# A change to a kernel

A Trainium2 kernel in raw Bass for eight cores. Each change is traced through the code before it is run; then its result is given, and at the end why.

## The inputs

From the reference program:

~~~python
kernel_name = 'mk_macaron_d1_jaxref_1024_f2a6c1'
def setup_inputs(seed: int = 0):
    np.random.seed(seed)
    _w = jnp.asarray
    def _L0_attn_setup():
        import jax, jax.numpy as jnp
        import numpy as np
        DIM = 1024
        HEADS = 16
        KDIM = DIM // 2
        VDIM = DIM
        DK = KDIM // HEADS
        DV = VDIM // HEADS
        LOW = 16
        NORMALIZER = 16.0
        EPS = 1e-05
        B, T = (2, 4096)
        def _gla_scan(q, k, v, gk):
            scale = DK ** (-0.5)
            def step(h, inp):
                qt, kt, vt, gt = inp
                h = h * jnp.exp(gt)[..., None] + kt[..., None] * vt[..., None, :]
                ot = jnp.einsum('bhk,bhkv->bhv', qt * scale, h)
                return (h, ot)
            h0 = jnp.zeros((q.shape[0], HEADS, DK, DV), q.dtype)
            xs = tuple((jnp.moveaxis(a, 1, 0) for a in (q, k, v, gk)))
            _, o = jax.lax.scan(step, h0, xs)
            return jnp.moveaxis(o, 0, 1)
        key = jax.random.key(seed)
        ks = jax.random.split(key, 9)
        def lin(k, sh, fan_in):
            return jax.random.normal(k, sh, jnp.float32) * fan_in ** (-0.5)
        return {'x': jax.random.normal(ks[0], (B, T, DIM), jnp.float32), 'Wq': lin(ks[1], (DIM, KDIM), DIM), 'Wk': lin(ks[2], (DIM, KDIM), DIM), 'Wv': lin(ks[3], (DIM, VDIM), DIM), 'Wgk1': lin(ks[4], (DIM, LOW), DIM), 'Wgk2': lin(ks[5], (LOW, KDIM), LOW), 'bgk2': jnp.zeros((KDIM,), jnp.float32), 'Wg': lin(ks[6], (DIM, VDIM), DIM), 'gnw': jnp.ones((DV,), jnp.float32), 'Wo': lin(ks[7], (VDIM, DIM), VDIM)}
    _L0_attn_in = _L0_attn_setup()
    def _L0_ffn_setup():
        import jax, jax.numpy as jnp
        import numpy as np
        INT8_MAX = 127.0
        def _absmax_scale(x, axes):
            amax = jnp.max(jnp.abs(x), axis=axes, keepdims=True)
            return jnp.maximum(amax, 1e-12) / INT8_MAX
        key = jax.random.key(seed)
        k1, k2 = jax.random.split(key)
        lhs = jax.random.normal(k1, (4, 8192, 1024), dtype=jnp.float32)
        rhs = jax.random.normal(k2, (1024, 1024), dtype=jnp.float32)
        return {'lhs': lhs, 'rhs': rhs}
    _L0_ffn_in = _L0_ffn_setup()
    _d = {
        "L0_attn_x": _L0_attn_in["x"],
        "L0_attn_Wq": _L0_attn_in["Wq"],
        "L0_attn_Wk": _L0_attn_in["Wk"],
        "L0_attn_Wv": _L0_attn_in["Wv"],
        "L0_attn_Wgk1": _L0_attn_in["Wgk1"],
        "L0_attn_Wgk2": _L0_attn_in["Wgk2"],
        "L0_attn_bgk2": _L0_attn_in["bgk2"],
        "L0_attn_Wg": _L0_attn_in["Wg"],
        "L0_attn_gnw": _L0_attn_in["gnw"],
        "L0_attn_Wo": _L0_attn_in["Wo"],
        "L0_ffn_rhs": _L0_ffn_in["rhs"],
    }
    _x0 = _d["L0_attn_x"]
    _d["L0_attn_x"] = jax.random.normal(jax.random.fold_in(jax.random.key(seed), 1), (1, 16384, 1024), dtype=_x0.dtype)
    del _x0
    return _d
~~~

## The kernel

This version passes the check below. Parts that the changes do not touch are left out, as marked.

~~~python
import contextlib
import numpy as np
import concourse.bass as bass
import concourse.mybir as mybir
from concourse.bass_utils import run_bass_kernel_spmd
F32 = mybir.dt.float32
BF16 = mybir.dt.bfloat16
I32 = mybir.dt.int32
AF = mybir.ActivationFunctionType
ALU = mybir.AluOpType
AX = mybir.AxisListType
D = 1024
H = 16
DK = 32
DV = 64
KD = 512
LOW = 16
EPS = 1e-5
SCALE = DK ** -0.5
NORM = 16.0
ROUND = 12582912.0
GMIN = -40.0
class Signal:
    def __init__(self, sem, keys):
        self.sem = sem
# ... lines 26 to 30 left out
def build_program(ntm=16, ntp=6):
    NP, NM = ntp // 2, ntm // 2
    NR = NP + NM
# ... lines 34 to 37 left out
    wk_d = nc.dram_tensor("wk", [D, KD], F32, kind="ExternalInput")
    wv_d = nc.dram_tensor("wv", [D, D], F32, kind="ExternalInput")
    wgk1_d = nc.dram_tensor("wgk1", [D, LOW], F32, kind="ExternalInput")
    wgk2_d = nc.dram_tensor("wgk2", [LOW, KD], F32, kind="ExternalInput")
    bgk2_d = nc.dram_tensor("bgk2", [KD], F32, kind="ExternalInput")
    wg_d = nc.dram_tensor("wg", [D, D], F32, kind="ExternalInput")
    gnw_d = nc.dram_tensor("gnw", [DV], F32, kind="ExternalInput")
    wo_d = nc.dram_tensor("wo", [D, D], F32, kind="ExternalInput")
    wf_d = nc.dram_tensor("wf", [D, D], F32, kind="ExternalInput")
    x2_d = nc.dram_tensor("x2s", [ntm * 128, D], F32)
    o_d = nc.dram_tensor("os", [ntm * 128, 2 * D], BF16)
# ... lines 49 to 51 left out
    sb = lambda name, cols, dt=F32: ctx.enter_context(nc.sbuf_tensor(name, [128, cols], dt))
    sem = lambda name: ctx.enter_context(nc.semaphore(name))
    WF = sb("WF", 8 * D, BF16)
    WQ = sb("WQ", 2 * 8 * KD, BF16)
    WK = sb("WK", 2 * 8 * KD, BF16)
    WV = sb("WV", 2 * 8 * D, BF16)
    WG = sb("WG", 2 * 8 * D, BF16)
    WG1 = sb("WG1", 8 * 2 * LOW, BF16)
    WG2 = sb("WG2", KD)
    BG = sb("BG", 4)
    GNP = sb("GNP", 1)
    ABC = sb("ABC", D)
# ... lines 64 to 70 stand in the diff
    SCR = sb("SCR", D)
    T1 = sb("T1", D, BF16)
    UQT = sb("UQT", 2 * D, BF16)
    UTH = sb("UTH", 8 * 256, BF16)
    UTL = sb("UTL", 8 * 256, BF16)
    ZS = sb("ZS", 256)
    BC = sb("BC", 4 * 256)
    EP = sb("EP", 4 * 256)
    QT = sb("QT", 4 * 256)
    KT = sb("KT", 4 * 256)
    KHN = sb("KHN", KD)
    VS = sb("VS", 2 * D)
    AM = sb("AM", 16 * 128)
    HS = sb("HS", 4 * DV)
    HBD = sb("HBD", 4 * 128)
    GS = sb("GS", 8 * 256)
    GT = sb("GT", 512)
    R0 = sb("R0", D)
    OFS = sb("OFS", 2 * D, BF16)
    BN = sb("BN", 24)
# ... lines 91 to 104 stand in the diff
    fronts = [(n, il) for n in range(NR) for il in range(2)]
    main = [(r, il) for r in range(NP, NR) for il in range(2)]
    halves = lambda keys: [k + (h,) for k in keys for h in range(2)]
    rounds = [(r,) for r in range(NR)]
    mains = [(r,) for r in range(NP, NR)]
    units = [(r, u) for r in range(NP, NR) for u in range(4)]
    tiles = [(t,) for t in range(ntm)]
    S = {}
    def signal(name, keys):
        S[name] = Signal(sem(name), keys)
    for nm in ("t_uq", "t_u", "v_t1", "v_x2", "v_var2", "v_u", "v_ul", "a_uq", "a_istd2", "a_uh"):
        signal(nm, fronts)
    for nm in ("t_tk", "t_s", "v_h", "a_khn"):
        signal(nm, fronts[:-1])
    for nm in ("t_f1", "v_f1", "t_v", "a_v"):
        signal(nm, halves(fronts))
    for nm in ("t_z", "t_gk", "a_z", "a_abs", "a_l", "a_ep", "a_em", "v_m", "v_bc", "v_var", "a_istd"):
        signal(nm, rounds)
    for nm in ("t_q", "v_qt"):
        signal(nm, halves(mains))
    for nm in ("t_k", "v_kt"):
        signal(nm, halves(rounds))
# ... lines 127 to 157 stand in the diff
    def done(ins, name, *key):
        s = S[name]
        s.passed += 1
        assert s.when[key] == s.passed, (name, key)
        ins.then_inc(s.sem, 1)
    def is_main(r):
        return r >= NP
    def state_bank(r, il):
        return 3 if il == 0 else (4 if is_main(r) else 7)
    unit_bank, unit_free, unit_ends = {}, {}, []
    def plan_unit(key, end):
        unit_bank[key] = len(unit_ends) % 2
        unit_free[key] = unit_ends[-2] if len(unit_ends) > 1 else None
        unit_ends.append(end)
    def plan_f1(n, il):
        for h in range(2):
            plan_unit(("f", n, il, h), ("v_f1", n, il, h))
    def plan_v(r, il, h):
        plan_unit(("v", r, il, h), ("a_v", r, il, h))
# ... lines 177 to 183 stand in the diff
            for h in range(2):
# ... lines 185 to 197 left out
    for t in range(ntm):
# ... lines 199 to 235 stand in the diff
                ins = e.matmul(ps, UQT[:, il * D + dt * 128:il * D + (dt + 1) * 128],
                               WF[:, dt * D + h * 512:dt * D + (h + 1) * 512], start=(dt == 0), stop=(dt == 7))
            done(ins, "t_f1", n, il, h)
# ... lines 239 to 260 stand in the diff
            for dt in range(8):
                c = lo * 8 * D + dt * D + h * 512
# ... lines 263 to 273 stand in the diff
                    dt = 4 * c + g
                    ins = e.matmul(bank(5)[g * 32:(g + 1) * 32, 0:256], WG1[:, dt * 32:(dt + 1) * 32],
                                   x[:, dt * 256:(dt + 1) * 256], start=(x is UTH and c == 0),
                                   stop=(x is UTL and c == 1), tile_position=(0, g * 32))
        done(ins, "t_z", r)
    def pe_gk(e, r):
        e.wait_ge(*at("a_z", r))
        if r > 0:
            e.wait_ge(*at("v_h", r - 1, 1))
# ... lines 283 to 286 left out
    def pe_qk(e, nm, w, r, u):
        ps = unit(e, nm, r, u)
        if nm == "k" and r == 0 and u == 0:
            e.wait_ge(*at("g_wk", 7))
        if nm == "q" and r == NP and u == 0:
            e.wait_ge(*at("g_lo", "wq", 7))
        for m in range(2):
            mc = 2 * u + m
            n = 0
            for lo, x in ((0, UTH), (0, UTL), (1, UTH)):
                for dt in range(8):
                    c = lo * 8 * KD + dt * KD + mc * 128
                    ins = e.matmul(ps[:, m * 256:(m + 1) * 256], w[:, c:c + 128], x[:, dt * 256:(dt + 1) * 256],
# ... lines 300 to 306 stand in the diff
            e.wait_ge(*at("g_lo", "wg", 7))
        for m in range(2):
            j = (2 * (u % 2) + m) * 2 + pr
            n = 0
            for lo, x in ((0, UTH), (0, UTL), (1, UTH)):
                for dt in range(8):
                    c = lo * 8 * D + dt * D + j * 128
# ... lines 314 to 326 stand in the diff
        done(ins, "t_tk", r, il)
    def pe_s(e, r, il):
# ... lines 329 to 331 left out
        if not is_main(r):
            if r > 0 and il == 0:
                e.wait_ge(*at("v_h", r - 1, 0))
        else:
            if il == 0 and r == NP:
                e.wait_ge(*at("v_h", r - 1, 1))
            if il == 1 and r + 1 < NR:
                e.wait_ge(*at("v_ul", r + 1, 0))
        for mc in range(4):
            for hh in range(4):
                h = mc * 4 + hh
                ins = e.matmul(bank(b)[hh * 32:(hh + 1) * 32, mc * DV:(mc + 1) * DV],
                               KHN[:, h * 32:(h + 1) * 32], VS[:, il * D + h * DV:il * D + (h + 1) * DV],
                               start=True, stop=True, tile_position=(0, hh * 32))
        done(ins, "t_s", r, il)
    def pe_a(e, r, il):
        e.wait_ge(*at("v_qt", r, 1))
# ... lines 349 to 355 stand in the diff
                cols = slice(mc * 256 + il * 128, mc * 256 + (il + 1) * 128)
                ins = e.matmul(bank(4 + hh)[:, mc * 128:(mc + 1) * 128], KT[rows, cols], QT[rows, cols],
                               start=True, stop=True, tile_position=(hh * 32, 0))
        done(ins, "t_a", r, il)
    def pe_o(e, r, il):
        e.wait_ge(*at("v_am", r, il))
        e.wait_ge(*at("a_v", r, il, 1))
        if il == 0:
            if r + 1 < NR:
                e.wait_ge(*at("a_khn", r, 1))
# ... lines 366 to 372 stand in the diff
                    h = mc * 4 + hh
                    e.matmul(bank(2 + pr)[par * 64:(par + 1) * 64, mc * 128:(mc + 1) * 128],
                             VS[:, il * D + h * DV:il * D + (h + 1) * DV],
# ... lines 376 to 378 left out
        for mc in range(4):
            for pr in range(2):
                rows = slice(pr * 64, (pr + 1) * 64)
                ins = e.matmul(bank(2 + pr)[:, mc * 128:(mc + 1) * 128], HBD[rows, mc * 128:(mc + 1) * 128],
                               QT[rows, mc * 256 + il * 128:mc * 256 + (il + 1) * 128],
                               start=False, stop=(mc == 3), tile_position=(pr * 64, 0), skip_group_check=True)
        done(ins, "t_o", r, il)
    def pe_ms(e, r, il):
        if il == 0:
# ... lines 388 to 406 stand in the diff
                for j in range(8):
                    b = xo + (j % 2) * 512 + (j // 2) * 128
# ... lines 409 to 417 stand in the diff
        done(ins, "t_uqb", t)
# ... lines 419 to 425 stand in the diff
            done(ins, "t_f2", t, h)
# ... lines 427 to 443 stand in the diff
            pe_v(e, r, 1, 1)
            if not is_main(r):
                pe_uq(e, r + 1, 0)
# ... lines 447 to 474 left out
            if more:
                pe_tk(e, r, 1)
# ... lines 477 to 491 stand in the diff
            if t <= ntm:
# ... lines 493 to 497 left out
    def dve_setup(e):
        e.memset(HS[:, :], 0.0)
        e.memset(KHN[:, 0:128], 1.0)
# ... lines 501 to 558 stand in the diff
        e.bn_stats(BN[:, il * 12:il * 12 + 6], src[:, 0:512])
        e.bn_stats(BN[:, il * 12 + 6:il * 12 + 12], src[:, 512:1024])
        e.drain()
        return e.bn_aggr(MV[:, 2 * il:2 * il + 2], BN[:, il * 12:il * 12 + 12])
    def dve_stats(e, n):
        for il in range(2):
            dst = (YB, SCR)[il]
# ... lines 566 to 585 left out
        for il in range(2):
            y = (YB, SCR)[il]
            e.tensor_scalar(y[:, :], y[:, :], AA[:, il:il + 1], ROUND, ALU.mult, op1=ALU.add)
    def dve_magic(e, n, il):
        if il == 1:
            e.wait_ge(*at("t_uq", n, 0))
        elif n > 0:
            e.wait_ge(*at("t_uq", n - 1, 1))
        e.drain()
        done(e.tensor_scalar(T1[:, :], (YB, SCR)[il][:, :], -ROUND, None, ALU.add), "v_t1", n, il)
# ... lines 596 to 602 stand in the diff
        ins = e.scalar_tensor_tensor(row(il), R0[:, :], SL[:, il:il + 1], row(il), ALU.mult, ALU.add)
# ... lines 604 to 611 left out
    def dve_ul(e, n, il):
        e.wait_ge(*at("a_uh", n, il))
        cols = lambda u: u[:, :].rearrange("p (c x) -> p c x", x=256)[:, :, il * 128:(il + 1) * 128]
        ps = PS[2 + il][:, :].rearrange("p (c x) -> p c x", x=128)
        done(e.tensor_tensor(cols(UTL), ps, cols(UTH), ALU.subtract), "v_ul", n, il)
# ... lines 617 to 650 left out
    def dve_h(e, r, il):
# ... lines 652 to 657 left out
        hs = HS[:, :].rearrange("p (c x) -> p c x", x=DV)
        last = EP[:, :].rearrange("p (c x) -> p c x", x=256)[:, :, il * 128 + 127:il * 128 + 128]
        done(e.tensor_tensor(hs, hs, last.broadcast_to([128, 4, DV]), ALU.mult), "v_h", r, il)
# ... lines 661 to 664 left out
    def dve_gs(e, r, u):
# ... lines 666 to 688 stand in the diff
            ps = bank(h) if t % 2 == 0 else bank(6 + h)
            done(e.tensor_tensor(x[:, c], x[:, c], ps, ALU.add), "v_x3", t, h)
# ... lines 691 to 718 left out
            done(e.tensor_tensor(R0[:, c], bank(2 + h), ABC[:, c], ALU.mult), "v_f2", t, h)
        e.drain()
        done(e.scalar_tensor_tensor(x, R0[:, :], STB[:, 8 + t % 4:9 + t % 4], x, ALU.mult, ALU.add), "v_y", t)
    def vector_body(e):
        dve_setup(e)
        for il in range(2):
            dve_apply(e, 0, il)
        for il in range(2):
# ... lines 727 to 737 stand in the diff
                dve_magic(e, r + 1, 0)
            if r > NP:
# ... lines 740 to 771 left out
            dve_gs(e, r, 1)
# ... lines 773 to 787 stand in the diff
            if t < ntm:
# ... lines 789 to 791 left out
    def act_istd(e, n):
        e.wait_ge(*at("v_var", n))
        e.activation(LNV, MV[:, 1:4:2], AF.Ln, bias=EPS)
        e.drain()
        done(e.activation(IST, LNV, AF.Exp, scale=-0.5), "a_istd", n)
# ... lines 797 to 801 left out
    def act_uq(e, n, il):
        e.wait_ge(*at("t_uq", n, il))
        done(e.copy(UQT[:, il * D:(il + 1) * D], bank(6 + il).bitcast(BF16)), "a_uq", n, il)
    def act_uh(e, n, il):
        e.wait_ge(*at("t_u", n, il))
        done(e.copy(UTH[:, :].rearrange("p (c x) -> p c x", x=256)[:, :, il * 128:(il + 1) * 128],
                    PS[2 + il][:, :].rearrange("p (c x) -> p c x", x=128)), "a_uh", n, il)
# ... lines 809 to 845 left out
    def act_sq(e, r, il):
# ... lines 847 to 849 left out
        e.drain()
# ... lines 851 to 864 stand in the diff
        n = (r - NP) * 2 + il
        e.wait_ge(*((d_o, 16 * n) if n > 0 else (d_gwo, 32 * 8)))
        done(e.copy(OFS[:, 0:D], R0[:, :]), "a_ofh", r, il)
    def act_istdb(e, t):
        e.wait_ge(*at("v_varb", t))
        i = t % 2
        e.activation(STB[:, 4 + i:5 + i], MV[:, 2 * i + 1:2 * i + 2], AF.Ln, bias=EPS)
        e.drain()
        done(e.activation(STB[:, 2 + i:3 + i], STB[:, 4 + i:5 + i], AF.Exp, scale=-0.5), "a_istdb", t)
# ... lines 874 to 907 stand in the diff
            act_uh(e, 0, il)
        for r in range(NR):
            more = r + 1 < NR
            act_v(e, r, 0, 0)
            if r > NP:
# ... lines 913 to 918 stand in the diff
                act_ofh(e, r - 1, 1)
            act_v(e, r, 1, 0)
# ... lines 921 to 943 left out
            act_g(e, r, 2)
# ... lines 945 to 959 stand in the diff
                act_istdb(e, t)
            if t <= ntm:
                act_uqb(e, t - 1)
    def gpsimd_body(e):
        e.iota(ST[:, 1:2].bitcast(I32), [[0, 1]], channel_multiplier=1)
# ... lines 965 to 979 stand in the diff
            w, c = todo[i]
            ncol = KD if w == "wq" else D
            if i >= 4:
                e.wait_ge(*at("g_lo", *todo[i - 4]))
            e.dma_start(STG[i % 4][:, 0:ncol], dram[w][c * 128:(c + 1) * 128, :]).then_inc(d_gst[i % 4], 16)
        for i in range(3):
            load(i)
        for i, (w, c) in enumerate(todo):
# ... lines 988 to 998 left out
            else:
                dst = WQ if w == "wq" else WG
# ... lines 1001 to 1009 left out
        for r in range(NP - 1, NR):
            for il in range(2):
                if (r, il) == (NP - 1, 0) or (r, il) == (NR - 1, 1):
                    continue
                e.wait_ge(*at("v_h", r, il))
                if is_main(r):
                    e.wait_ge(*at("t_o", r, il))
                src = HS[:, :].rearrange("p (c x) -> p c x", x=DV)
                dst = HBD[:, :].rearrange("p (c y x) -> p c y x", y=2, x=DV)
# ... lines 1019 to 1021 left out
    def x_load(e, n, il):
        if n > 0:
            e.wait_ge(*at("v_u", n - 1, il))
            if is_main(n - 1):
                e.wait_ge(d_x2[il], 16 * (n - NP))
        e.dma_start(row(il), x_d[(2 * n + il) * 128:(2 * n + il + 1) * 128, :]).then_inc(d_x[il], 16)
    def x_spill(e, n, il):
        t = (n - NP) * 2 + il
        e.wait_ge(*at("v_x2", n, il))
        e.dma_start(x2_d[t * 128:(t + 1) * 128, :], row(il)).then_inc(d_x2[il], 16)
    def o_store(e, r, il):
# ... lines 1033 to 1058 stand in the diff
                    x_spill(e, n, il)
            if n + 1 < NR:
# ... lines 1061 to 1065 left out
        e.wait_ge(*at("t_v", NR - 1, 1, 1))
        e.wait_ge(d_gwo, 32 * 8)
        for c in range(8):
            e.dma_start(WV[:, c * D:(c + 1) * D], woh_d[c * 128:(c + 1) * 128, :]).then_inc(d_wo, 16)
# ... lines 1070 to 1083 stand in the diff
        block.tensor(tensor_body)
# ... lines 1085 to 1092 left out
def kernel(L0_attn_x, L0_attn_Wq, L0_attn_Wk, L0_attn_Wv, L0_attn_Wgk1,
# ... lines 1094 to 1102 left out
    ws = {
# ... lines 1104 to 1107 left out
    ws = {k: np.ascontiguousarray(np.asarray(v, dtype=np.float32))
          for k, v in ws.items()}
# ... lines 1110 to 1116 left out
~~~

## The check

Each version is built for the chip and then run in the instruction-level simulator with its race detector on. The run must end, and the outputs must be finite and agree with the reference within bounds. A version can fail by a data race, a semaphore race, a deadlock, NaN or inf, wrong values, a read of memory that it has not written, or a refusal by the build. The simulator fills memory that was never written with NaN and refuses most reads of bytes that still belong to an earlier tile.

## Change 1, to the kernel above

~~~diff
--- before.py
+++ after.py
@@ -64,7 +64,8 @@
     IDF = sb("IDF", 128)
     IDB = sb("IDB", 128, BF16)
     MASK = sb("MASK", 128, BF16)
-    ONESB = sb("ONESB", 128)
+    MEAN = sb("MEAN", 32)
+    BACK = sb("BACK", 128)
     PAR = sb("PAR", 2)
     XS = sb("XS", 2 * D)
     YB = sb("YB", D)
@@ -91,14 +92,16 @@
     MV = sb("MV", 4)
     ST = sb("ST", 16)
     STB = sb("STB", 16)
+    AMC = sb("AMC", 64)
     AMX8, RS8, SL8 = sb("AMX8", 8), sb("RS8", 8), sb("SL8", 8)
     PS = [ctx.enter_context(nc.psum_tensor(f"PS{i}", [128, 1024], F32)) for i in range(4)]
     def bank(i, n=1):
         return PS[i // 2][:, (i % 2) * 512:(i % 2 + n) * 512]
     WFS = WG[:, :].bitcast(F32)
-    WKS = WQ[:, :].bitcast(F32)
     STG = [AM[:, 0:D], AM[:, D:2 * D], GS[:, 0:D], GS[:, D:2 * D]]
-    ABX, DG = KT, QT
+    WVS = STG + [WQ[:, c * 2 * D:(c + 1) * 2 * D].bitcast(F32) for c in range(4)]
+    WKS = [STG[c // 2][:, (c % 2) * KD:(c % 2 + 1) * KD] for c in range(8)]
+    DG, DGS = QT, VS
     W1S = BC[:, 0:8 * LOW]
     OT = [WQ[:, i * 2 * D:(i + 1) * 2 * D] for i in range(4)]
     X2 = [WK[:, i * 2 * D:(i + 1) * 2 * D].bitcast(F32) for i in range(4)]
@@ -127,31 +130,38 @@
     for nm in ("t_a", "t_o", "v_am", "a_ofh", "v_ofl"):
         signal(nm, main)
     signal("g_hbd", [(NP - 1, 1)] + main[:-1])
-    for nm in ("a_sq", "t_ms", "a_ms", "a_rs", "v_of"):
+    for nm in ("a_sq", "a_rb", "v_or", "v_of"):
         signal(nm, halves(main))
+    for nm in ("t_ms", "a_rs", "t_rb"):
+        signal(nm, main)
     for nm in ("t_g", "a_g", "v_gc", "a_sg"):
         signal(nm, units)
     for nm in ("t_wo", "v_x3", "t_f2", "v_f2"):
         signal(nm, halves(tiles))
     for nm in ("v_varb", "a_istdb", "v_t1b", "t_uqb", "a_uqb", "v_y"):
         signal(nm, tiles)
-    for nm in ("g_const", "v_const", "t_abt", "v_dg", "t_bc", "a_rsb", "v_wf"):
+    for nm in ("g_const", "v_const", "v_w1", "v_sl", "v_dg", "t_rsb", "a_dgs", "t_abc", "a_abc"):
         signal(nm, [()])
     chunks8 = [(c,) for c in range(8)]
-    for nm in ("a_wvh", "v_wvl", "g_wkh", "g_wk", "v_wfm"):
+    A_ROUND = (0, 2, 4, 6)
+    for nm in ("a_wvh", "g_wvl", "g_wkh", "g_wk", "v_wfm"):
         signal(nm, chunks8)
+    signal("t_wft", chunks8)
+    signal("v_wft", chunks8)
+    signal("a_wfm", [(c,) for c in A_ROUND])
+    signal("a_wfr", [(c,) for c in A_ROUND])
+    signal("v_wfr", [(c,) for c in range(8) if c not in A_ROUND])
     signal("g_hi", [(w, c) for w in ("wq", "wg", "wo") for c in range(8)])
     signal("g_lo", [(w, c) for w in ("wq", "wg", "wo") for c in range(8)])
     signal("g_sc", chunks8)
-    signal("a_abw", chunks8)
-    signal("v_abw", chunks8[1:])
     d_x, d_x2 = [sem("d_x0"), sem("d_x1")], [sem("d_x20"), sem("d_x21")]
     d_wf = [sem(f"d_wf{c}") for c in range(8)]
     d_wk = [sem(f"d_wk{c}") for c in range(2)]
-    d_st = [sem(f"d_st{c}") for c in range(4)]
+    d_wv = [sem(f"d_wv{c}") for c in range(8)]
     d_gst = [sem(f"d_gst{c}") for c in range(4)]
     d_small, d_gwo, d_wo, d_o = sem("d_small"), sem("d_gwo"), sem("d_wo"), sem("d_o")
-    d_b = [sem(f"d_b{i}") for i in range(4)]
+    d_bo = [sem(f"d_bo{i}") for i in range(4)]
+    d_bx = [sem(f"d_bx{i}") for i in range(4)]
     d_y = [sem(f"d_y{i}") for i in range(4)]
     def at(name, *key):
         return S[name].sem, S[name].when[key]
@@ -177,7 +187,6 @@
     def plan_k(r, u):
         plan_unit(("k", r, u), ("v_kt", r, u))
     plan_f1(0, 0)
-    plan_f1(0, 1)
     for r in range(NR):
         more = r + 1 < NR
         for il in range(2):
@@ -199,37 +208,51 @@
         if t % 2 == 0:
             for h in range(2):
                 plan_unit(("w", t, h), ("v_x3", t, h))
+    def f1_bank(n, il, h):
+        return bank(2 + h) if (n, il) == (0, 1) else bank(unit_bank["f", n, il, h])
     def unit(e, *key):
         if unit_free[key] is not None:
             e.wait_ge(*at(*unit_free[key]))
         return bank(unit_bank[key])
     def pe_setup(e):
         e.wait_ge(*at("v_const"))
-        e.wait_ge(*at("v_abw", 7))
-        for j in range(8):
-            ins = e.transpose(bank(4 + j // 4)[:, (j % 4) * 128:(j % 4 + 1) * 128],
-                              ABX[:, j * 128:(j + 1) * 128], IDF[:, :])
-        done(ins, "t_abt")
+        for c in range(8):
+            e.wait_ge(d_wf[c], 16)
+            if c >= 2:
+                e.wait_ge(*at("v_wft", c - 2))
+            for j in range(8):
+                ins = e.transpose(bank(2 * (c % 2) + j // 4)[:, (j % 4) * 128:(j % 4 + 1) * 128],
+                                  WFS[:, c * D + j * 128:c * D + (j + 1) * 128], IDF[:, :])
+            done(ins, "t_wft", c)
         e.wait_ge(*at("v_dg"))
-        for i, src in enumerate((DG, ABX)):
-            for h in range(2):
-                ins = e.matmul(bank(4 + 2 * i + h), KHN[:, 0:128], src[:, h * 512:(h + 1) * 512],
-                               start=True, stop=True)
-        done(ins, "t_bc")
+        for h in range(2):
+            ins = e.matmul(bank(4 + h), KHN[:, 0:128], DG[:, h * 512:(h + 1) * 512], start=True, stop=True)
+        done(ins, "t_rsb")
+        pe_uq(e, 0, 0)
+        pe_uq(e, 0, 1)
+        e.wait_ge(*at("a_dgs"))
+        e.wait_ge(*at("a_uq", 0, 1))
+        for h in range(2):
+            ins = e.matmul(bank(6 + h), KHN[:, 0:128], DGS[:, h * 512:(h + 1) * 512], start=True, stop=True)
+        done(ins, "t_abc")
+        for dt in range(8):
+            e.wait_ge(*at("a_wfr" if dt in A_ROUND else "v_wfr", dt))
+            for il in range(2):
+                for h in range(2):
+                    ins = e.matmul(f1_bank(0, il, h), UQT[:, il * D + dt * 128:il * D + (dt + 1) * 128],
+                                   WF[:, dt * D + h * 512:dt * D + (h + 1) * 512], start=(dt == 0), stop=(dt == 7))
+                    if dt == 7:
+                        done(ins, "t_f1", 0, il, h)
     def pe_uq(e, n, il):
         e.wait_ge(*at("v_t1", n, il))
         if n > NP + 1:
-            e.wait_ge(*at("a_ms", n - 2, 1, 1))
-        elif n == 0:
-            e.wait_ge(*at("a_rsb"))
+            e.wait_ge(*at("a_rb", n - 2, 1, 1))
         for dt in range(8):
             ins = e.transpose(bank(6 + il).bitcast(BF16)[:, dt * 128:(dt + 1) * 128],
                               T1[:, dt * 128:(dt + 1) * 128], IDB[:, :])
         done(ins, "t_uq", n, il)
     def pe_f1(e, n, il):
         e.wait_ge(*at("a_uq", n, il))
-        if n == 0:
-            e.wait_ge(*at("v_wf"))
         for h in range(2):
             ps = unit(e, "f", n, il, h)
             for dt in range(8):
@@ -239,22 +262,19 @@
     def pe_u(e, n, il):
         e.wait_ge(*at("v_u", n, il))
         if n > NP:
-            if il == 0:
-                e.wait_ge(*at("v_am", n - 1, 1))
-            else:
-                e.wait_ge(*at("a_ms", n - 1, 0, 1))
-        elif n > 0 and il == 1:
-            e.wait_ge(*at("v_h", n - 1, 1))
+            e.wait_ge(*at("a_rb", n - 1, 0, il))
+        elif il == 1:
+            e.wait_ge(*(at("v_h", n - 1, 1) if n > 0 else at("a_abc")))
         src = (YB, SCR)[il]
         for dt in range(8):
             ins = e.transpose(bank(4 + 2 * il + dt // 4)[:, (dt % 4) * 128:(dt % 4 + 1) * 128],
                               src[:, dt * 128:(dt + 1) * 128], IDF[:, :])
         done(ins, "t_u", n, il)
-    def pe_v(e, r, il, h):
+    def pe_v(e, r, il, h, between=()):
         if h == 0:
             e.wait_ge(*at("v_ul", r, il))
         if r == 0 and il + h == 0:
-            e.wait_ge(*at("v_wvl", 7))
+            e.wait_ge(*at("g_wvl", 7))
         ps = unit(e, "v", r, il, h)
         n = 0
         for x, lo in ((UTH, 0), (UTH, 1), (UTL, 0)):
@@ -263,11 +283,16 @@
                 ins = e.matmul(ps, x[:, dt * 256 + il * 128:dt * 256 + (il + 1) * 128], WV[:, c:c + 512],
                                start=(n == 0), stop=(n == 23))
                 n += 1
+                for k, other in between:
+                    if k == n:
+                        other()
         done(ins, "t_v", r, il, h)
     def pe_z(e, r):
         e.wait_ge(*at("v_ul", r, 1))
+        if r > NP:
+            e.wait_ge(*at("a_rb", r - 1, 1, 0))
         if r == 0:
-            e.wait_ge(*at("v_const"))
+            e.wait_ge(*at("v_w1"))
         for x in (UTH, UTL):
             for c in range(2):
                 for g in range(4):
@@ -300,7 +325,7 @@
                                    start=(n == 0), stop=(n == 23))
                     n += 1
         done(ins, "t_" + nm, r, u)
-    def pe_g(e, r, u, between=None):
+    def pe_g(e, r, u, between=()):
         pr = u // 2
         ps = unit(e, "g", r, u)
         if r == NP and u == 0:
@@ -314,13 +339,14 @@
                     ins = e.matmul(ps[:, m * 256:(m + 1) * 256], WG[:, c:c + 128], x[:, dt * 256:(dt + 1) * 256],
                                    start=(n == 0), stop=(n == 23))
                     n += 1
-            if m == 0 and between is not None:
-                between()
+                    for k, other in between:
+                        if k == 24 * m + n:
+                            other()
         done(ins, "t_g", r, u)
     def pe_tk(e, r, il):
         e.wait_ge(*at("v_kt", r, 1))
         if r > NP and il == 0:
-            e.wait_ge(*at("v_of", r - 1, 1, 1))
+            e.wait_ge(*at("v_or", r - 1, 1, 1))
         for mc in range(4):
             ins = e.transpose(bank(2)[:, mc * 128:(mc + 1) * 128],
                               KT[:, mc * 256 + il * 128:mc * 256 + (il + 1) * 128], IDF[:, :])
@@ -349,7 +375,7 @@
         if il == 0:
             e.wait_ge(*at("v_m", r))
             if r + 1 == NR:
-                e.wait_ge(*at("a_ms", r - 1, 1, 1))
+                e.wait_ge(*at("a_rb", r - 1, 1, 1))
         for mc in range(4):
             for hh in range(4):
                 rows = slice(hh * 32, (hh + 1) * 32)
@@ -366,7 +392,7 @@
             e.wait_ge(*at("v_h", r, 0))
         for pr in range(2):
             if il == 1:
-                e.wait_ge(*at("v_of", r, 0, pr))
+                e.wait_ge(*at("v_or", r, 0, pr))
             for mc in range(4):
                 for par in range(2):
                     hh = pr * 2 + par
@@ -388,19 +414,30 @@
             e.wait_ge(*at("v_am", r, 1))
         elif r + 1 < NR:
             e.wait_ge(*at("v_ul", r + 1, 1))
-        for pr in range(2):
-            e.wait_ge(*at("a_sq", r, il, pr))
-            ins = e.matmul(bank(6 + pr), ONESB[:, :], R0[:, pr * 512:(pr + 1) * 512], start=True, stop=True)
-            done(ins, "t_ms", r, il, pr)
-    def pe_wo(e, t):
-        e.wait_ge(d_b[t % 4], 32 * (t // 4 + 1))
+        for g in range(4):
+            if g % 2 == 0:
+                e.wait_ge(*at("a_sq", r, il, g // 2))
+            ins = e.matmul(bank(6)[g * 32:(g + 1) * 32, 0:256], MEAN[:, :], R0[:, g * 256:(g + 1) * 256],
+                           start=True, stop=True, tile_position=(0, g * 32))
+        done(ins, "t_ms", r, il)
+    def pe_rb(e, r, il):
+        e.wait_ge(*at("a_rs", r, il))
+        if il == 1 and r + 1 < NR:
+            e.wait_ge(*at("v_h", r, 1))
+        for g in range(4):
+            rows = slice(g * 32, (g + 1) * 32)
+            ins = e.matmul(bank(4 + g)[:, 0:256], BACK[rows, :], ZS[rows, :],
+                           start=True, stop=True, tile_position=(g * 32, 0))
+        done(ins, "t_rb", r, il)
+    def pe_wo(e, t, between=()):
+        e.wait_ge(d_bo[t % 4], 16 * (t // 4 + 1))
         if t == 0:
             e.wait_ge(d_wo, 32 * 8)
         for h in range(2):
             if t % 2 == 0:
                 ps = unit(e, "w", t, h)
             else:
-                e.wait_ge(*(at("v_x3", t - 2, h) if t > 2 else at("a_ms", NR - 1, 1, h)))
+                e.wait_ge(*(at("v_x3", t - 2, h) if t > 2 else at("a_rb", NR - 1, 1, 1)))
                 ps = bank(6 + h)
             n = 0
             for xo, lo in ((0, 0), (0, 1), (D, 0)):
@@ -409,9 +446,14 @@
                     c = lo * 8 * D + j * D + h * 512
                     ins = e.matmul(ps, OT[t % 4][:, b:b + 128], WV[:, c:c + 512], start=(n == 0), stop=(n == 23))
                     n += 1
+                    for k, other in between:
+                        if k == 24 * h + n:
+                            other()
             done(ins, "t_wo", t, h)
     def pe_uqb(e, t):
         e.wait_ge(*at("v_t1b", t))
+        if t < 2:
+            e.wait_ge(*at("a_rb", NR - 1, 1, 1))
         for dt in range(8):
             ins = e.transpose(bank(4 + t % 2).bitcast(BF16)[:, dt * 128:(dt + 1) * 128],
                               T1[:, dt * 128:(dt + 1) * 128], IDB[:, :])
@@ -419,7 +461,7 @@
     def pe_f2(e, t):
         e.wait_ge(*at("a_uqb", t))
         for h in range(2):
-            e.wait_ge(*(at("v_f2", t - 1, h) if t > 0 else at("v_of", NR - 1, 1, h)))
+            e.wait_ge(*(at("v_f2", t - 1, h) if t > 0 else at("v_or", NR - 1, 1, h)))
             for dt in range(8):
                 ins = e.matmul(bank(2 + h), UQT[:, (t % 2) * D + dt * 128:(t % 2) * D + (dt + 1) * 128],
                                WF[:, dt * D + h * 512:dt * D + (h + 1) * 512], start=(dt == 0), stop=(dt == 7))
@@ -427,17 +469,13 @@
     def tensor_body(e):
         pe_setup(e)
         for il in range(2):
-            pe_uq(e, 0, il)
-        for il in range(2):
-            pe_f1(e, 0, il)
-        for il in range(2):
             pe_u(e, 0, il)
         for r in range(NR):
             more = r + 1 < NR
             pe_v(e, r, 0, 0)
             if r > NP:
                 pe_ms(e, r - 1, 1)
-            pe_v(e, r, 0, 1)
+            pe_v(e, r, 0, 1, between=((12, lambda: pe_rb(e, r - 1, 1)),) if r > NP else ())
             pe_z(e, r)
             pe_v(e, r, 1, 0)
             pe_gk(e, r)
@@ -477,15 +515,14 @@
             pe_g(e, r, 2)
             pe_o(e, r, 0)
             pe_a(e, r, 1)
-            pe_g(e, r, 3, between=lambda: pe_ms(e, r, 0))
+            pe_g(e, r, 3, between=((24, lambda: pe_ms(e, r, 0)), (40, lambda: pe_rb(e, r, 0))))
             if more:
                 for il in range(2):
                     pe_u(e, r + 1, il)
             pe_o(e, r, 1)
             if more:
                 pe_s(e, r, 1)
-        pe_wo(e, 0)
-        pe_ms(e, NR - 1, 1)
+        pe_wo(e, 0, between=((24, lambda: pe_ms(e, NR - 1, 1)), (34, lambda: pe_rb(e, NR - 1, 1))))
         for t in range(1, ntm + 2):
             if t < ntm:
                 pe_wo(e, t)
@@ -501,58 +538,51 @@
         for i in range(4):
             for c in range(2):
                 e.memset(PAR[i * 32:(i + 1) * 32, c:c + 1], 1.0 if i % 2 == c else 0.0)
-        for i in range(2):
-            for c in range(2):
-                e.memset(ONESB[i * 64:(i + 1) * 64, c * 64:(c + 1) * 64], 1.0 / DV if i == c else 0.0)
+        e.memset(MEAN[:, :], 0.0)
         e.wait_ge(*at("g_const"))
         colf, pidx = DG[:, 0:128].bitcast(I32), ST[:, 0:1]
         e.tensor_copy(pidx, ST[:, 1:2].bitcast(I32))
         e.drain()
         e.tensor_scalar(MASK[:, :], colf, pidx, None, ALU.is_ge)
         e.tensor_scalar(IDF[:, :], colf, pidx, None, ALU.is_equal)
-        e.tensor_scalar(IDB[:, :], colf, pidx, None, ALU.is_equal)
-        e.wait_ge(d_small, 16 * 22)
-        w1 = WG1[:, :].rearrange("p (c x) -> p c x", x=2 * LOW)
-        src = W1S.rearrange("p (c x) -> p c x", x=LOW)
-        e.tensor_copy(w1[:, :, 0:LOW], src)
-        e.drain()
-        done(e.tensor_tensor(w1[:, :, LOW:2 * LOW], src, w1[:, :, 0:LOW], ALU.subtract), "v_const")
+        done(e.tensor_scalar(IDB[:, :], colf, pidx, None, ALU.is_equal), "v_const")
+        e.drain()
+        for c in range(2):
+            e.memset(MEAN[c * 64:(c + 1) * 64, c:c + 1], 1.0 / DV)
+            for i in range(4):
+                rows = slice(i * 32, (i + 1) * 32)
+                e.tensor_copy(BACK[rows, c * 64:(c + 1) * 64],
+                              IDF[rows, i * 32 + c:i * 32 + c + 1].broadcast_to([32, 64]))
         dve_stats(e, 0)
-        for c in range(1, 8):
-            e.wait_ge(*at("a_abw", c))
-            if c > 1:
-                e.wait_ge(*at("v_abw", c - 1))
-            done(e.tensor_tensor(ABX[:, :], ABX[:, :], VS[:, (c % 2) * D:(c % 2 + 1) * D], ALU.max), "v_abw", c)
+        for c in range(8):
+            e.wait_ge(*at("t_wft", c))
+            done(e.tensor_reduce(AMC[:, c * 8:(c + 1) * 8], PS[c % 2][:, :].rearrange("p (n x) -> p n x", x=128),
+                                 AX.X, ALU.max, apply_absolute_value=True), "v_wft", c)
+        e.drain()
+        e.tensor_reduce(AMX8[:, :], AMC[:, :].rearrange("p (c n) -> p n c", n=8), AX.X, ALU.max)
+        e.drain()
+        e.tensor_scalar(SL8[:, :], AMX8[:, :], 1e-12, 1.0 / 127.0, ALU.max, op1=ALU.mult)
+        e.drain()
+        e.reciprocal(RS8[:, :], SL8[:, :])
+        done(e.tensor_scalar(AMX8[:, :], SL8[:, :], 0.5, None, ALU.mult), "v_sl")
+        e.drain()
+        done(e.tensor_tensor(DG[:, :].rearrange("p (j x) -> p j x", x=128),
+                             IDF[:, :].unsqueeze(1).broadcast_to([128, 8, 128]),
+                             RS8[:, :].unsqueeze(2).broadcast_to([128, 8, 128]), ALU.mult), "v_dg")
         dve_scales(e, 0)
-        e.wait_ge(*at("t_abt"))
-        e.drain()
-        e.tensor_reduce(AMX8[:, :], PS[2][:, :].rearrange("p (n x) -> p n x", x=128), AX.X, ALU.max,
-                        apply_absolute_value=True)
-        e.drain()
-        e.tensor_scalar(SL8[:, :], AMX8[:, :], 1e-12, 1.0 / 127.0, ALU.max, op1=ALU.mult)
-        e.drain()
-        e.reciprocal(RS8[:, :], SL8[:, :])
-        e.tensor_scalar(AMX8[:, :], SL8[:, :], 0.5, None, ALU.mult)
-        e.drain()
-        for j in range(8):
-            e.tensor_scalar(DG[:, j * 128:(j + 1) * 128], IDF[:, :], RS8[:, j:j + 1], None, ALU.mult)
-            ins = e.tensor_scalar(ABX[:, j * 128:(j + 1) * 128], IDF[:, :], AMX8[:, j:j + 1], None, ALU.mult)
-        done(ins, "v_dg")
         dve_magic(e, 0, 0)
-        e.wait_ge(*at("a_rsb"))
-        for c in range(8):
-            done(e.tensor_tensor(WFS[:, c * D:(c + 1) * D], WFS[:, c * D:(c + 1) * D], R0[:, :], ALU.mult),
-                 "v_wfm", c)
-        dve_magic(e, 0, 1)
-        for c in range(8):
-            e.wait_ge(*at("v_wfm", c))
-            ins = e.tensor_scalar(WF[:, c * D:(c + 1) * D], WFS[:, c * D:(c + 1) * D], ROUND, -ROUND,
-                                  ALU.add, op1=ALU.add)
-        done(ins, "v_wf")
-        for c in range(8):
-            e.wait_ge(*at("a_wvh", c))
-            done(e.tensor_tensor(WV[:, (8 + c) * D:(9 + c) * D], STG[c % 4], WV[:, c * D:(c + 1) * D],
-                                 ALU.subtract), "v_wvl", c)
+        e.wait_ge(*at("t_rsb"))
+        for c, back in ((0, None), (1, None), (2, 1), (3, None), (4, 3), (5, None), (6, 5), (7, None), (None, 7)):
+            if c == 2:
+                dve_magic(e, 0, 1)
+            if c is not None:
+                ws = WFS[:, c * D:(c + 1) * D]
+                done(e.tensor_tensor(ws, ws, PS[2][:, :], ALU.mult), "v_wfm", c)
+            if back is not None:
+                e.wait_ge(*at("v_wfm", back))
+                done(e.tensor_scalar(WF[:, back * D:(back + 1) * D], WFS[:, back * D:(back + 1) * D], ROUND, -ROUND,
+                                     ALU.add, op1=ALU.add), "v_wfr", back)
+        e.wait_ge(*at("a_abc"))
     def row(il):
         return XS[:, il * D:(il + 1) * D]
     def bn(e, src, il):
@@ -596,7 +626,7 @@
     def dve_apply(e, n, il):
         for h in range(2):
             e.wait_ge(*at("t_f1", n, il, h))
-            ps = bank(unit_bank["f", n, il, h])
+            ps = f1_bank(n, il, h)
             done(e.tensor_tensor(R0[:, h * 512:(h + 1) * 512], ps, ABC[:, h * 512:(h + 1) * 512], ALU.mult),
                  "v_f1", n, il, h)
         e.drain()
@@ -666,23 +696,23 @@
         e.wait_ge(*at("a_sg", r, u))
         g = GS[:, u * 512:(u + 1) * 512]
         e.tensor_tensor(g, g, GT[:, :], ALU.mult)
+    def dve_or(e, r, il):
+        for pr in range(2):
+            e.wait_ge(*at("a_rb", r, il, pr))
+            rs = R0[:, pr * 512:(pr + 1) * 512]
+            done(e.tensor_tensor(rs, rs, bank(2 + pr), ALU.mult), "v_or", r, il, pr)
     def dve_of(e, r, il):
         gs = GS[:, :].rearrange("p (j i t) -> p j i t", i=2, t=128)
+        e.drain()
         for pr in range(2):
-            if pr == 1 and il == 0:
-                dve_gs(e, r, 3)
-            e.wait_ge(*at("a_rs", r, il, pr))
-            e.drain()
-            rs = R0[:, pr * 512:(pr + 1) * 512]
-            e.tensor_tensor(rs.rearrange("p (j t) -> p j t", t=128), rs.rearrange("p (j t) -> p j t", t=128),
-                            gs[:, pr * 4:(pr + 1) * 4, il, :], ALU.mult)
-            e.drain()
-            done(e.tensor_tensor(rs, rs, bank(2 + pr), ALU.mult), "v_of", r, il, pr)
+            rs = R0[:, pr * 512:(pr + 1) * 512].rearrange("p (j t) -> p j t", t=128)
+            done(e.tensor_tensor(rs, rs, gs[:, pr * 4:(pr + 1) * 4, il, :], ALU.mult), "v_of", r, il, pr)
     def dve_ofl(e, r, il):
         e.wait_ge(*at("a_ofh", r, il))
         done(e.tensor_tensor(OFS[:, D:2 * D], R0[:, :], OFS[:, 0:D], ALU.subtract), "v_ofl", r, il)
     def dve_x3(e, t):
         x, y = X2[t % 4], (YB, SCR)[t % 2]
+        e.wait_ge(d_bx[t % 4], 16 * (t // 4 + 1))
         for h in range(2):
             e.wait_ge(*at("t_wo", t, h))
             c = slice(h * 512, (h + 1) * 512)
@@ -727,11 +757,18 @@
             dve_u(e, 0, il)
         for il in range(2):
             dve_ul(e, 0, il)
+        e.wait_ge(d_small, 16 * 22)
+        w1 = WG1[:, :].rearrange("p (c x) -> p c x", x=2 * LOW)
+        src = W1S.rearrange("p (c x) -> p c x", x=LOW)
+        e.tensor_copy(w1[:, :, 0:LOW], src)
+        e.drain()
+        done(e.tensor_tensor(w1[:, :, LOW:2 * LOW], src, w1[:, :, 0:LOW], ALU.subtract), "v_w1")
         for r in range(NR):
             more = r + 1 < NR
             if more:
                 dve_stats(e, r + 1)
             if r > NP:
+                dve_or(e, r - 1, 1)
                 dve_of(e, r - 1, 1)
             if more:
                 dve_scales(e, r + 1)
@@ -773,15 +810,19 @@
             dve_gc(e, r, 2)
             dve_gs(e, r, 2)
             dve_am(e, r, 1)
+            dve_or(e, r, 0)
             dve_gc(e, r, 3)
+            if more:
+                dve_ul(e, r + 1, 0)
+            dve_gs(e, r, 3)
             dve_of(e, r, 0)
             if more:
-                for il in range(2):
-                    dve_ul(e, r + 1, il)
+                dve_ul(e, r + 1, 1)
             dve_ofl(e, r, 0)
             if more:
                 dve_h(e, r, 1)
         dve_x3(e, 0)
+        dve_or(e, NR - 1, 1)
         dve_of(e, NR - 1, 1)
         dve_ofl(e, NR - 1, 1)
         for t in range(1, ntm + 2):
@@ -851,14 +892,15 @@
         for pr in range(2):
             done(e.activation(R0[:, pr * 512:(pr + 1) * 512], bank(2 + pr), AF.Square), "a_sq", r, il, pr)
     def act_rs(e, r, il):
+        e.wait_ge(*at("t_ms", r, il))
+        e.activation(ZS[:, :], bank(6)[:, 0:256], AF.Ln, bias=EPS)
+        e.drain()
+        done(e.activation(ZS[:, :], ZS[:, :], AF.Exp, scale=-0.5), "a_rs", r, il)
+    def act_rb(e, r, il):
+        e.wait_ge(*at("t_rb", r, il))
         for pr in range(2):
-            e.wait_ge(*at("t_ms", r, il, pr))
-            rs = R0[:, pr * 512:(pr + 1) * 512]
-            done(e.activation(rs, bank(6 + pr), AF.Ln, bias=EPS), "a_ms", r, il, pr)
-        e.drain()
-        for pr in range(2):
-            rs = R0[:, pr * 512:(pr + 1) * 512]
-            done(e.activation(rs, rs, AF.Exp, scale=-0.5), "a_rs", r, il, pr)
+            done(e.copy(R0[:, pr * 512:(pr + 1) * 512].rearrange("p (b x) -> p b x", x=256),
+                        PS[2 + pr][:, :].rearrange("p (b x) -> p b x", x=512)[:, :, 0:256]), "a_rb", r, il, pr)
     def act_ofh(e, r, il):
         for pr in range(2):
             e.wait_ge(*at("v_of", r, il, pr))
@@ -874,34 +916,35 @@
     def act_uqb(e, t):
         e.wait_ge(*at("t_uqb", t))
         done(e.copy(UQT[:, (t % 2) * D:(t % 2 + 1) * D], bank(4 + t % 2).bitcast(BF16)), "a_uqb", t)
+    def act_wvh(e, c):
+        e.wait_ge(d_wv[c], 16)
+        done(e.copy(WV[:, c * D:(c + 1) * D], WVS[c]), "a_wvh", c)
     def act_setup(e):
-        for c in range(8):
-            e.dma_start(W1S[:, c * LOW:(c + 1) * LOW], wgk1_d[c * 128:(c + 1) * 128, :]).then_inc(d_small, 16)
-        for c in range(8):
-            e.dma_start(WG2[c * LOW:(c + 1) * LOW, :], wgk2_d[:, :]).then_inc(d_small, 16)
+        for il in range(2):
+            x_load(e, 0, il)
+        act_istd(e, 0)
         for c in range(4):
-            e.dma_start(BG[:, c:c + 1], bgk2_d[c * 128:(c + 1) * 128].rearrange(
-                "(p o) -> p o", o=1)).then_inc(d_small, 16)
-        for h in range(2):
-            e.dma_start(GNP[h * 64:(h + 1) * 64, 0:1], gnw_d[:].rearrange("(p o) -> p o", o=1)).then_inc(
-                d_small, 16)
-        act_istd(e, 0)
-        for c in range(8):
-            e.wait_ge(d_wf[c], 16)
-            if c > 2:
-                e.wait_ge(*at("v_abw", c - 2))
-            dst = VS[:, (c % 2) * D:(c % 2 + 1) * D] if c > 0 else ABX[:, :]
-            done(e.activation(dst, WFS[:, c * D:(c + 1) * D], AF.Abs), "a_abw", c)
-        e.wait_ge(*at("t_bc"))
-        e.copy(R0[:, :], PS[2][:, :])
-        done(e.copy(ABC[:, :], PS[3][:, :]), "a_rsb")
-        for c in range(8):
-            e.wait_ge(d_st[c % 4], 16 * (c // 4 + 1))
-            done(e.copy(WV[:, c * D:(c + 1) * D], STG[c % 4]), "a_wvh", c)
+            act_wvh(e, c)
+        e.wait_ge(*at("v_sl"))
+        for j in range(8):
+            ins = e.activation(DGS[:, j * 128:(j + 1) * 128], IDF[:, :], AF.Identity, scale=AMX8[:, j:j + 1])
+        done(ins, "a_dgs")
+        act_uq(e, 0, 0)
+        act_uq(e, 0, 1)
+        for i, c in enumerate(A_ROUND):
+            ws = WFS[:, c * D:(c + 1) * D]
+            e.wait_ge(*at("v_wfm", c))
+            done(e.activation(ws, ws, AF.Copy, bias=ROUND), "a_wfm", c)
+            if i == 0:
+                e.wait_ge(*at("t_abc"))
+                done(e.copy(ABC[:, :], PS[3][:, :]), "a_abc")
+            else:
+                act_wvh(e, 3 + i)
+            e.wait_ge(*at("a_wfm", c))
+            done(e.activation(WF[:, c * D:(c + 1) * D], ws, AF.Copy, bias=-ROUND), "a_wfr", c)
+        act_wvh(e, 7)
     def scalar_body(e):
         act_setup(e)
-        for il in range(2):
-            act_uq(e, 0, il)
         for il in range(2):
             act_istd2(e, 0, il)
         for il in range(2):
@@ -913,6 +956,8 @@
                 act_rs(e, r - 1, 1)
             if more:
                 act_istd(e, r + 1)
+            if r > NP:
+                act_rb(e, r - 1, 1)
             act_v(e, r, 0, 1)
             act_z(e, r)
             if r > NP:
@@ -945,15 +990,18 @@
             act_sg(e, r, 2)
             act_sq(e, r, 0)
             act_rs(e, r, 0)
+            act_rb(e, r, 0)
             act_g(e, r, 3)
+            if more:
+                act_uh(e, r + 1, 0)
             act_sg(e, r, 3)
             if more:
-                for il in range(2):
-                    act_uh(e, r + 1, il)
+                act_uh(e, r + 1, 1)
             act_ofh(e, r, 0)
             act_sq(e, r, 1)
+        act_rs(e, NR - 1, 1)
+        act_rb(e, NR - 1, 1)
         act_istdb(e, 0)
-        act_rs(e, NR - 1, 1)
         act_ofh(e, NR - 1, 1)
         for t in range(1, ntm + 2):
             if t < ntm:
@@ -965,15 +1013,19 @@
         e.iota(DG[:, 0:128].bitcast(I32), [[1, 128]], channel_multiplier=0)
         done(e.drain(), "g_const")
         for c in range(8):
+            e.wait_ge(*at("a_wvh", c))
+            done(e.tensor_tensor(WV[:, (8 + c) * D:(9 + c) * D], WVS[c], WV[:, c * D:(c + 1) * D],
+                                 ALU.subtract), "g_wvl", c)
+        for c in range(8):
             e.wait_ge(d_wk[c // 4], 16 * 4)
-            done(e.tensor_copy(WK[:, c * KD:(c + 1) * KD], WKS[:, c * KD:(c + 1) * KD]), "g_wkh", c)
+            done(e.tensor_copy(WK[:, c * KD:(c + 1) * KD], WKS[c]), "g_wkh", c)
         for c in range(8):
             e.wait_ge(*at("g_wkh", c))
-            done(e.tensor_tensor(WK[:, (8 + c) * KD:(9 + c) * KD], WKS[:, c * KD:(c + 1) * KD],
-                                 WK[:, c * KD:(c + 1) * KD], ALU.subtract), "g_wk", c)
+            done(e.tensor_tensor(WK[:, (8 + c) * KD:(9 + c) * KD], WKS[c], WK[:, c * KD:(c + 1) * KD],
+                                 ALU.subtract), "g_wk", c)
         e.wait_ge(*at("g_wk", 7))
-        e.wait_ge(*at("v_wvl", 7))
-        e.wait_ge(*at("v_wf"))
+        e.wait_ge(*at("v_wfr", 7))
+        e.wait_ge(*at("a_wfr", A_ROUND[-1]))
         todo = [(w, c) for w in ("wq", "wg", "wo") for c in range(8)]
         dram = {"wq": wq_d, "wg": wg_d, "wo": wo_d}
         def load(i):
@@ -1033,26 +1085,35 @@
         t = (r - NP) * 2 + il
         e.wait_ge(*at("v_ofl", r, il))
         e.dma_start(o_d[t * 128:(t + 1) * 128, :], OFS[:, :]).then_inc(d_o, 16)
-    def b_load(e, t):
-        s = t % 4
+    def b_load_o(e, t):
         if t >= 4:
             e.wait_ge(*at("t_wo", t - 4, 1))
-            e.wait_ge(d_y[s], 16 * (t // 4))
         e.wait_ge(d_o, 16 * (t + 1))
+        e.dma_start(OT[t % 4], o_d[t * 128:(t + 1) * 128, :]).then_inc(d_bo[t % 4], 16)
+    def b_load_x(e, t):
+        if t >= 4:
+            e.wait_ge(d_y[t % 4], 16 * (t // 4))
         e.wait_ge(d_x2[t % 2], 16 * (t // 2 + 1))
-        e.dma_start(OT[s], o_d[t * 128:(t + 1) * 128, :]).then_inc(d_b[s], 16)
-        e.dma_start(X2[s], x2_d[t * 128:(t + 1) * 128, :]).then_inc(d_b[s], 16)
+        e.dma_start(X2[t % 4], x2_d[t * 128:(t + 1) * 128, :]).then_inc(d_bx[t % 4], 16)
     def sync_body(e):
-        for il in range(2):
-            x_load(e, 0, il)
         for c in range(8):
             e.dma_start(WFS[:, c * D:(c + 1) * D], wf_d[c * 128:(c + 1) * 128, :]).then_inc(d_wf[c], 16)
         for c in range(8):
-            e.dma_start(WKS[:, c * KD:(c + 1) * KD], wk_d[c * 128:(c + 1) * 128, :]).then_inc(d_wk[c // 4], 16)
+            e.dma_start(WVS[c], wv_d[c * 128:(c + 1) * 128, :]).then_inc(d_wv[c], 16)
         for c in range(8):
-            if c >= 4:
-                e.wait_ge(*at("v_wvl", c - 4))
-            e.dma_start(STG[c % 4], wv_d[c * 128:(c + 1) * 128, :]).then_inc(d_st[c % 4], 16)
+            e.dma_start(W1S[:, c * LOW:(c + 1) * LOW], wgk1_d[c * 128:(c + 1) * 128, :]).then_inc(d_small, 16)
+        for c in range(8):
+            e.dma_start(WG2[c * LOW:(c + 1) * LOW, :], wgk2_d[:, :]).then_inc(d_small, 16)
+        for c in range(4):
+            e.dma_start(BG[:, c:c + 1], bgk2_d[c * 128:(c + 1) * 128].rearrange(
+                "(p o) -> p o", o=1)).then_inc(d_small, 16)
+        for h in range(2):
+            e.dma_start(GNP[h * 64:(h + 1) * 64, 0:1], gnw_d[:].rearrange("(p o) -> p o", o=1)).then_inc(
+                d_small, 16)
+        for c in range(8):
+            if c % 2 == 0:
+                e.wait_ge(*at("g_wvl", c // 2))
+            e.dma_start(WKS[c], wk_d[c * 128:(c + 1) * 128, :]).then_inc(d_wk[c // 4], 16)
         for n in range(NR):
             if is_main(n):
                 for il in range(2):
@@ -1070,14 +1131,17 @@
             e.dma_start(WV[:, (8 + c) * D:(9 + c) * D], wol_d[c * 128:(c + 1) * 128, :]).then_inc(d_wo, 16)
         e.wait_ge(*at("t_k", NR - 1, 1))
         for t in range(4):
-            b_load(e, t)
+            b_load_o(e, t)
+            b_load_x(e, t)
         for il in range(2):
             o_store(e, NR - 1, il)
         for t in range(ntm):
+            if t + 4 < ntm:
+                b_load_o(e, t + 4)
             e.wait_ge(*at("v_y", t))
             e.dma_start(y_d[t * 128:(t + 1) * 128, :], X2[t % 4]).then_inc(d_y[t % 4], 16)
             if t + 4 < ntm:
-                b_load(e, t + 4)
+                b_load_x(e, t + 4)
         for s in range(4):
             e.wait_ge(d_y[s], 16 * (ntm // 4))
     with nc.Block("all") as block:
~~~

### Trace

1. Hunks in order.
   - Buffers: ONESB becomes MEAN [128,32], BACK [128,128] and AMC [128,64]. WVS is STG plus four fp32 views of WQ, WKS moves into STG, DGS is VS.
   - Signals: new a_rb, v_or, t_rb, g_wvl, t_wft, v_wft, a_wfm, a_wfr, v_wfr, v_w1, v_sl; d_b splits into d_bo and d_bx.
   - Plan: (f,0,1) leaves the unit plan; `f1_bank` gives it banks 2,3.
   - PE: setup transposes WF, forms RS and ABC, and runs f1 of round 0. pe_ms writes bank 6 only; pe_rb writes banks 4..7; `between` becomes a list.
   - DVE: weight scales, odd chunks' rounding, dve_or split from dve_of, dve_ul moved.
   - ACT: x loads, DGS, even chunks' rounding, rs through ZS, rb into R0.
   - Pool: WV low parts. SP: load order, b_load split.

2. Space. The nearly full SBUF needs a byte sum. WF, WQ, WK, WV, WG take 114688. WG1 through ABC bring 121364, the masks with ONESB and PAR 122908, XS through UTL 153628, ZS through KT 171036, KHN through OFS 210972, and the rest about 211308. The change adds 128+512+256-512 = 384, giving 211692; rounding the small tensors to 32 bytes adds under 100. The Trainium skill's SBUF page leaves about 208 KiB = 212992 usable. It fits.

3. Weight maximum. Chunk c goes to banks 0,1 or 2,3 through `bank(2 * (c % 2) + j // 4)`; DVE reduces PS[c%2]. At c=0,1 no wait is needed; c=2 waits v_wft(0), c=7 waits v_wft(5). AMC column c*8+j holds the maximum for output column j*128+p, and `"p (c n) -> p n c"` reduces over c. Drains separate AMC, AMX8, SL8 and RS8. AMX8 is overwritten only after SL8 was drained. Values are right.

4. Is v_const too early, now that it sits on IDB with no drain before it? IDF is the preceding write on the same strict-FIFO engine, and the increment is on the last writer. BACK reads IDF after the following `e.drain()`. MEAN's zero fill is drained before its 1/DV entries. Closed.

5. Setup PSUM. t_rsb fills banks 4,5, read as PS[2], the only PSUM operand of v_wfm. pe_uq(0,0) and (0,1) fill banks 6 and 7. t_abc overwrites 6,7 after `a_uq 0,1`, which follows a_uq(0,0) on ACT. pe_u(0,0) takes 4,5 after v_u, hence after DVE's weight loop; pe_u(0,1) takes 6,7 after a_abc. f1 uses banks 0..3 after v_dg, which follows v_wft(7). The four t_f1 signals come in key order at dt=7.

6. Rounding. The DVE pairs give back=1,3,5,7, each after its v_wfm. ACT takes 0,2,4,6: `AF.Copy, bias=ROUND` into WFS, then a wait on a_wfm, then `-ROUND` into WF. The affine rounds once in fp32, so integers up to 127 land exactly in bf16. PE waits on a_wfr or v_wfr by dt. How the builder encodes a float bias on Copy is not printed; the engine accepts an immediate bias.

7. Setup cycle? DVE reaches dve_magic(0,1) at c==2 after t_uq(0,0); PE has issued that after v_t1(0,0). ACT does wvh 0..3, waits v_sl, builds DGS, then both uq, then a_wfm(0), then t_abc, which PE issues after a_dgs and a_uq. PE then waits a_wfr(0), which comes after a_abc on ACT and needs nothing later from PE. Pool's g_wvl(4..7) follow a_wvh(4..7); SP's WK loads need only g_wvl(0..3). No cycle.

8. Staging reuse. WKS[c] lies in STG[c//2], and the load at even c waits g_wvl(c//2), itself after a_wvh(c//2), so both readers are done. Pool reuses STG, WQ and WG after g_wk(7), v_wfr(7) and a_wfr(6); ACT's reads of WVS[4..7] were awaited by g_wvl. WQ as 8192 bf16 columns holds exactly four fp32 rows of 1024.

9. Small loads. `d_small, 16 * 22` matches 8+8+4+2 and precedes v_w1; pe_z(0) waits v_w1. WG2 is read in pe_gk after it, so the removed wait in v_const leaves no early printed reader. x_load(0) moves to ACT; SP's next load waits v_u(0), so d_x has no mixed increments.

10. Mean and spread. MEAN puts head means on partitions 32g and 32g+1 of bank 6; the other rows are zero, and Ln(0+EPS) is finite. BACK has ones only in rows 32g+c for columns 64c..64c+63, so ZS spreads properly. Row tile g writes bank 4+g: different row tiles in different banks, as the PSUM page of the Trainium skill demands. act_rb maps banks 4,5 to R0[0:512] and 6,7 to the rest.

11. ZS now has two uses. ACT order in round r>NP is rs(r-1,1), istd, rb(r-1,1), v, z(r). rb waited t_rb, so PE has read ZS before z overwrites it. rs(r,0) comes after gk, whose result ACT consumed; rs(r,1) comes after t_rb(r,0). Closed by `e.wait_ge(*at("t_rb", r, il))`.

12. Banks 4..7, middle round. pe_ms(r,0) waits v_am(r,1), which frees pe_a's four banks; rb(r,0) follows a_rs. pe_u(r+1,il) waits a_rb(r,0,il), precisely the bank pair. pe_s(r,1) in bank 4 waits v_ul(r+1,0). pe_ms(r,1) waits v_ul(r+1,1); rb(r,1) adds v_h(r,1) for bank 4. pe_z in bank 5 waits a_rb(...,0). pe_gk's bank lines are left out, but its a_z wait follows all of rb on ACT.

13. Last round. rb(NR-1,1) has no v_h wait, yet pe_s(NR-1,1) does not run, and a_sq(NR-1,1) follows a_rb(NR-1,0) on ACT. pe_uqb(0,1) and pe_wo(1) wait a_rb(NR-1,1,1); pe_f2(0) waits v_or.

14. Main-loop cycle? PE's g(r,3) at k=24 and 40 needs v_am(r,1), a_sq and a_rs, all ahead of DVE's dve_or and ACT's act_g(3). Then DVE gc(3), ul(0), gs(3), of and ACT g(3), uh(0), sg(3), uh(1), ofh match in order. In pe_wo(0), ms at 24 and rb at 34 need ACT only; dve_x3(0) waits behind them. Counters 24*m+n hit each k once.

15. R0 and banks 2,3. dve_or multiplies by bank 2+pr after a_rb; pe_o(r,1) and pe_tk wait v_or. dve_of drains first, which covers gs(3) as well.

16. Final stage. OT reload t+4 waits t_wo(t,1); X2 reload waits d_y. PE waits d_bo, DVE waits d_bx, each 16*(t//4+1), with one load per slot in flight. At t=11, d_o 256 is reached since all sixteen stores were issued.

17. Weighing. No printed line leaves an access open. The riskiest new access is pe_rb's write over banks 4..7 while round r+1 has begun; `e.wait_ge(*at("v_h", r, 1))` with pe_ms's v_ul wait closes it. The remaining doubt is builder acceptance of the Copy bias and left-out lines. The forecast is a pass.

Verdict before the run: it passes the check (chance of passing: 85 in 100).

### Result

The version passed the check. It also gave the right result on a Trainium2 chip.

## Why change 1 passed

A near version failed with a data race:

~~~text
PsumBankConflict: PSUM bank conflict (core 0): PE WRITE(PS3) and the earlier PE WRITE(PS3) both use PSUM bank 6, partitions 0-31, and nothing orders them: the earlier instruction is PE instruction #1705 and engine PE is only synchronized with PE instructions through #1688. PSUM collision: two Tensor Engine matmuls from different row tiles (stationary operands at SBUF partitions 0 and 32, tiling mode 32x128) write the same PSUM bank quadrant (partitions 0-127 and 0-127) without ordering. The PE array runs different row tiles of one tiling mode concurrently; on trn2 this is NRT error 1004 (PSUM_COLLISION) at 4 or more fp32 columns per matmul and silently wrong sums at 1-2 columns.
[cut]
~~~

From that version to this one (the hunks that bear on the fault; 9 others are left out):

~~~diff
--- before.py
+++ after.py
@@ -171,6 +171,4 @@
         assert s.when[key] == s.passed, (name, key)
         ins.then_inc(s.sem, 1)
-    def ms_bank(r, il):
-        return 4 if (r, il) == main[-1] else 6
     def is_main(r):
         return r >= NP
@@ -418,23 +418,25 @@
             if g % 2 == 0:
                 e.wait_ge(*at("a_sq", r, il, g // 2))
-            ins = e.matmul(bank(ms_bank(r, il))[g * 32:(g + 1) * 32, 0:256], MEAN[:, :], R0[:, g * 256:(g + 1) * 256],
+            ins = e.matmul(bank(6)[g * 32:(g + 1) * 32, 0:256], MEAN[:, :], R0[:, g * 256:(g + 1) * 256],
                            start=True, stop=True, tile_position=(0, g * 32))
         done(ins, "t_ms", r, il)
     def pe_rb(e, r, il):
         e.wait_ge(*at("a_rs", r, il))
+        if il == 1 and r + 1 < NR:
+            e.wait_ge(*at("v_h", r, 1))
         for g in range(4):
             rows = slice(g * 32, (g + 1) * 32)
-            ins = e.matmul(bank(ms_bank(r, il) + g // 2)[:, (g % 2) * 256:(g % 2 + 1) * 256], BACK[rows, :],
-                           ZS[rows, :], start=True, stop=True, tile_position=(g * 32, 0))
+            ins = e.matmul(bank(4 + g)[:, 0:256], BACK[rows, :], ZS[rows, :],
+                           start=True, stop=True, tile_position=(g * 32, 0))
         done(ins, "t_rb", r, il)
-    def pe_wo(e, t, hs=(0, 1)):
+    def pe_wo(e, t, between=()):
         e.wait_ge(d_bo[t % 4], 16 * (t // 4 + 1))
         if t == 0:
             e.wait_ge(d_wo, 32 * 8)
-        for h in hs:
+        for h in range(2):
             if t % 2 == 0:
                 ps = unit(e, "w", t, h)
             else:
-                e.wait_ge(*(at("v_x3", t - 2, h) if t > 2 else at("a_rb", NR - 1, 0, 1)))
+                e.wait_ge(*(at("v_x3", t - 2, h) if t > 2 else at("a_rb", NR - 1, 1, 1)))
                 ps = bank(6 + h)
             n = 0
@@ -900,5 +900,6 @@
         e.wait_ge(*at("t_rb", r, il))
         for pr in range(2):
-            done(e.copy(R0[:, pr * 512:(pr + 1) * 512], bank(ms_bank(r, il) + pr)), "a_rb", r, il, pr)
+            done(e.copy(R0[:, pr * 512:(pr + 1) * 512].rearrange("p (b x) -> p b x", x=256),
+                        PS[2 + pr][:, :].rearrange("p (b x) -> p b x", x=512)[:, :, 0:256]), "a_rb", r, il, pr)
     def act_ofh(e, r, il):
         for pr in range(2):
~~~

The place most likely to break is the spreading matmul in `pe_rb`. Its four matmuls take `BACK[rows, :]` from partitions 0, 32, 64 and 96, so they are four row tiles, and PE program order does not keep row tiles apart in time.

This version writes `bank(4 + g)[:, 0:256]`, one bank for each row tile. `act_rb` gathers the four half-filled banks with the `[:, :, 0:256]` view. Reuse by later work follows `a_rb`; the added `v_h` wait instead holds `pe_rb` itself behind the earlier use of bank 4 by `pe_s`.

The near version wrote `bank(ms_bank(r, il) + g // 2)`. With base 6, g=0 and g=1 both fell in bank 6, in different columns but on the same quadrants. The message reports two PE writes of PS3, bank 6, with stationary operands at partitions 0 and 32 in mode 32x128. It names no function, but the changed `pe_rb` lines fit exactly, so that pair is very likely.

The deciding rule stands in the message and in the Trainium skill's PSUM page: unordered matmuls from different row tiles of one tiling mode may not write one bank quadrant, whatever the columns. At 256 columns each, both give error 1004.

`pe_ms` may share bank 6, because its tiles at `(0, g * 32)` are column tiles.

The trace in hindsight. Step 10 decided it: "Row tile g writes bank 4+g", the exact property that the near version lacked. The sums recount: 211692 bytes against about 208 KiB, 22 small loads, and d_o 256 at t=11.

Step 17 ranked reuse of banks 4..7 as riskiest; the near run points instead to the clash inside `pe_rb`, already closed in step 10.

Step 4 leans on strict FIFO for IDF's completion, a thin ground. Step 11 rests on left-out ACT and `pe_gk` lines for ZS; step 12 says that `pe_gk`'s bank lines are unseen. The pass settles the builder's acceptance of the float Copy bias, and the chip run gave the right result as well.

To carry over. When a matmul is split over several `tile_position` row offsets, list the PSUM bank of each row tile: unordered row tiles of one tiling mode need separate banks or quadrants, and disjoint columns of one bank do not suffice. Then check that the reader of the output follows the new bank layout.
